# A change to a kernel

A Trainium2 kernel in raw Bass for eight cores. Each change is traced through the code before it is run; then its result is given, and at the end why.

## The inputs

From the reference program:

~~~python
kernel_name = 'mk_prb_d1_jaxref_1024_ab427d'
def setup_inputs(seed: int = 0):
    np.random.seed(seed)
    _w = jnp.asarray
    def _L0_attn_setup():
        import jax, jax.numpy as jnp
        import numpy as np
        import math
        D_MODEL = 1024
        EMB = 1024
        key = jax.random.key(seed)
        ks = jax.random.split(key, 9)
        s = 1.0 / math.sqrt(EMB)
        x = jax.random.normal(ks[0], (4, 2048, EMB), dtype=jnp.float32)
        W1 = jax.random.uniform(ks[1], (EMB, EMB), minval=-s, maxval=s)
        b1 = jax.random.uniform(ks[2], (EMB,), minval=-s, maxval=s)
        W2 = jax.random.uniform(ks[3], (EMB, EMB), minval=-s, maxval=s)
        b2 = jax.random.uniform(ks[4], (EMB,), minval=-s, maxval=s)
        W3 = jax.random.uniform(ks[5], (EMB, EMB), minval=-s, maxval=s)
        b3 = jax.random.uniform(ks[6], (EMB,), minval=-s, maxval=s)
        W4 = jax.random.uniform(ks[7], (EMB, EMB), minval=-s, maxval=s)
        b4 = jax.random.uniform(ks[8], (EMB,), minval=-s, maxval=s)
        return {'x': x, 'W1': W1, 'b1': b1, 'W2': W2, 'b2': b2, 'W3': W3, 'b3': b3, 'W4': W4, 'b4': b4}
    _L0_attn_in = _L0_attn_setup()
    def _L0_ffn_setup():
        import jax, jax.numpy as jnp
        import numpy as np
        OUT_FEATURES = 512
        IN_FEATURES = 512
        def _unfold_tt(G1, G2):
            W = jnp.einsum('abcd,cefg->abefdg', G1, G2)
            return W.reshape(OUT_FEATURES, IN_FEATURES)
        key = jax.random.key(seed)
        ks = jax.random.split(key, 5)
        std = np.sqrt(2.0 / IN_FEATURES).astype(np.float32)
        x = jax.random.normal(ks[0], (8, 4096, 2 * IN_FEATURES), dtype=jnp.float32)
        G1_R = jax.random.uniform(ks[1], (1, 32, 4, 32), jnp.float32, -std, std)
        G2_R = jax.random.uniform(ks[2], (4, 16, 1, 16), jnp.float32, -std, std)
        G1_I = jax.random.uniform(ks[3], (1, 32, 4, 32), jnp.float32, -std, std)
        G2_I = jax.random.uniform(ks[4], (4, 16, 1, 16), jnp.float32, -std, std)
        bias_real = jnp.zeros((OUT_FEATURES,), jnp.float32)
        bias_imag = jnp.zeros((OUT_FEATURES,), jnp.float32)
        return {'x': x, 'G1_R': G1_R, 'G2_R': G2_R, 'G1_I': G1_I, 'G2_I': G2_I, 'bias_real': bias_real, 'bias_imag': bias_imag}
    _L0_ffn_in = _L0_ffn_setup()
    _d = {
        "L0_attn_x": _L0_attn_in["x"],
        "L0_attn_W1": _L0_attn_in["W1"],
        "L0_attn_b1": _L0_attn_in["b1"],
        "L0_attn_W2": _L0_attn_in["W2"],
        "L0_attn_b2": _L0_attn_in["b2"],
        "L0_attn_W3": _L0_attn_in["W3"],
        "L0_attn_b3": _L0_attn_in["b3"],
        "L0_attn_W4": _L0_attn_in["W4"],
        "L0_attn_b4": _L0_attn_in["b4"],
        "L0_ffn_G1_R": _L0_ffn_in["G1_R"],
        "L0_ffn_G2_R": _L0_ffn_in["G2_R"],
        "L0_ffn_G1_I": _L0_ffn_in["G1_I"],
        "L0_ffn_G2_I": _L0_ffn_in["G2_I"],
        "L0_ffn_bias_real": _L0_ffn_in["bias_real"],
        "L0_ffn_bias_imag": _L0_ffn_in["bias_imag"],
    }
    _x0 = _d["L0_attn_x"]
    _d["L0_attn_x"] = jax.random.normal(jax.random.fold_in(jax.random.key(seed), 1), (8, 4096, 1024), dtype=_x0.dtype)
    del _x0
    return _d
~~~

## The kernel

This version passes the check below. Parts that the changes do not touch are left out, as marked.

~~~python
import numpy as np
import concourse.bass as bass
import concourse.mybir as mybir
from concourse.bass_utils import run_bass_kernel_spmd
from contextlib import ExitStack
F32 = mybir.dt.float32
BF16 = mybir.dt.bfloat16
AF = mybir.ActivationFunctionType
ALU = mybir.AluOpType
AX = mybir.AxisListType
D = 1024
NCORES = 8
SCALE = 0.03125
T = 4096
NT = T // 128
NTB = T // 512
NGRP = NT // 4
NP = NT // 2
NF1 = 28
AFOLD = 13
NPE = 8
def build_nc():
    nc = bass.Bass("TRN2", target_bir_lowering=False,
                   dynamic_dma_scratch_size=4096)
    x_d = nc.dram_tensor("x", [T, D], F32, kind="ExternalInput").ap()
    w1_d = nc.dram_tensor("W1", [D, D], F32, kind="ExternalInput").ap()
    b1_d = nc.dram_tensor("b1", [D], F32, kind="ExternalInput").ap()
    w2_d = nc.dram_tensor("W2", [D, D], F32, kind="ExternalInput").ap()
    b2_d = nc.dram_tensor("b2", [D], F32, kind="ExternalInput").ap()
    w3_d = nc.dram_tensor("W3", [D, D], F32, kind="ExternalInput").ap()
    b3_d = nc.dram_tensor("b3", [D], F32, kind="ExternalInput").ap()
    w4_d = nc.dram_tensor("W4", [D, D], F32, kind="ExternalInput").ap()
    b4_d = nc.dram_tensor("b4", [D], F32, kind="ExternalInput").ap()
    g1r_d = nc.dram_tensor("G1R", [1, 32, 4, 32], F32, kind="ExternalInput").ap()
    g2r_d = nc.dram_tensor("G2R", [4, 16, 1, 16], F32, kind="ExternalInput").ap()
    g1i_d = nc.dram_tensor("G1I", [1, 32, 4, 32], F32, kind="ExternalInput").ap()
    g2i_d = nc.dram_tensor("G2I", [4, 16, 1, 16], F32, kind="ExternalInput").ap()
    br_d = nc.dram_tensor("brl", [512], F32, kind="ExternalInput").ap()
    bi_d = nc.dram_tensor("bim", [512], F32, kind="ExternalInput").ap()
    out_d = nc.dram_tensor("out", [T, D], F32, kind="ExternalOutput").ap()
    y_d = nc.dram_tensor("y_scratch", [T, D], F32, kind="Internal").ap()
    q_d = nc.dram_tensor("q_scratch", [NGRP, 128, 4096], BF16, kind="Internal").ap()
    es = ExitStack()
    E = es.enter_context
    XT = E(nc.sbuf_tensor("XT", [128, 8, T], BF16))
    V = E(nc.sbuf_tensor("V", [128, NT, D], BF16))
    T1 = E(nc.sbuf_tensor("T1", [128, 16, 512], BF16))
    T2 = E(nc.sbuf_tensor("T2", [128, 16, 512], BF16))
    T4 = E(nc.sbuf_tensor("T4", [128, 16, 512], BF16))
    PT = E(nc.sbuf_tensor("PT", [128, 5, 16, 128], BF16))
    Et = E(nc.sbuf_tensor("Et", [128, 4096], BF16))
    gq = E(nc.sbuf_tensor("gq", [128, 2, 8, 128], BF16))
    y = E(nc.sbuf_tensor("y", [128, 2, D], F32))
    XS = E(nc.sbuf_tensor("XS", [128, 4, 128], BF16))
    XS2 = E(nc.sbuf_tensor("XS2", [128, 4, 128], BF16))
    b1c = E(nc.sbuf_tensor("b1c", [128, 8], BF16))
    cc = E(nc.sbuf_tensor("cc", [128, 9], F32))
    su = E(nc.sbuf_tensor("su", [128, 1], F32))
    rstd = E(nc.sbuf_tensor("rstd", [128, NT], F32))
    nmr = E(nc.sbuf_tensor("nmr", [128, NT], F32))
    c2 = E(nc.sbuf_tensor("c2", [128, NT], F32))
    rraw = E(nc.sbuf_tensor("rraw", [128, NT], F32))
    rrow = E(nc.sbuf_tensor("rrow", [128, NT], F32))
    mx8 = E(nc.sbuf_tensor("mx8", [128, 8], F32))
    mxv = E(nc.sbuf_tensor("mxv", [128, 1], F32))
    mxr = E(nc.sbuf_tensor("mxr", [128, 1], F32))
    ngm = E(nc.sbuf_tensor("ngm", [128, 2], F32))
    r4 = E(nc.sbuf_tensor("r4", [128, 2, 4], F32))
    fx = E(nc.sbuf_tensor("fx", [128, 1], F32))
    r2 = E(nc.sbuf_tensor("r2", [128, 2], F32))
    rsm = E(nc.sbuf_tensor("rsm", [128, 1], F32))
    rrv = E(nc.sbuf_tensor("rrv", [128, 2], F32))
    A = T4[:, :, :].rearrange("p k n -> p (k n)").rearrange("p (a n) -> p a n", a=8)
# ... lines 74 to 76 left out
    GT = (PT[:, 0:2, :, :].rearrange("p s a n -> p (s a n)")
# ... lines 78 to 82 left out
    cb = t1f[:, 2048:3072]
    ub = t1f[:, 3072:4096]
    xg = [t1f[:, 0:1024], t1f[:, 1024:2048], y[:, 0, :], Et[:, 2048:4096].bitcast(F32)]
    stage4 = [y[:, 0, :], y[:, 1, :], t1f[:, 0:1024], t1f[:, 1024:2048]]
    xsum = [XS, XS2]
# ... lines 88 to 105 left out
           for ri in range(2)]
    g2e = [aflat[0:64, 1024 + 128 * ri:1152 + 128 * ri].rearrange("p (d g) -> p d g", d=8)
           for ri in range(2)]
    g1x = [Wf[:, :, 1024 + 256 * ri:1280 + 256 * ri].bitcast(F32)
           .rearrange("p q (b c) -> p q b c", b=32) for ri in range(2)]
    g2x = [gq[:, 0, ri, :].bitcast(F32).rearrange("p (c e) -> p c e", c=4)
           for ri in range(2)]
    identF = aflat[:, 2432:2560]
    g1n = [aflat[:, 2560 + 32 * ri:2592 + 32 * ri] for ri in range(2)]
    g2n = [aflat[0:64, 2624 + 16 * ri:2640 + 16 * ri] for ri in range(2)]
    bn8 = aflat[0:24, 2656:2784]
    gtf = gtflat.bitcast(F32)
    wacc, wtmp = [gtf[:, 1024 * v:1024 * (v + 1)]
                  .rearrange("p (q b e) -> p q b e", q=2, b=32) for v in range(2)]
    rep = ub.bitcast(BF16).rearrange("p (s j n) -> p s j n", s=2, j=8)
    b2rep = rep[:, 0]
    b3rep = rep[:, 1]
    ring = E(nc.psum_tensor("ring", [128, 2048], F32))
    po = E(nc.psum_tensor("po", [128, 1024], F32))
    pf = E(nc.psum_tensor("pf", [128, 1024], F32))
    bank = [ring[:, 512 * b:512 * (b + 1)] for b in range(4)]
    pt = [bank[b].bitcast(BF16).rearrange("p (j n) -> p j n", j=8) for b in range(2)]
    big = [po, pf]
    obank = [po[:, 0:512], po[:, 512:1024], pf[:, 0:512], pf[:, 512:1024]]
    junk = T2[:, 14:16, :].rearrange("p k n -> p (k n)")
    R, W0, W1, W2 = obank
    b11, b12 = V[:, 0:16, 0:512], V[:, 0:16, 512:1024]
    b21, b22 = V[:, 16:32, 0:512], V[:, 16:32, 512:1024]
    fold = ([(m, 0) for m in range(4)] + [(8, 0)] + [(m, 0) for m in range(4, 8)]
            + [(8, 1)] + [(m, 1) for m in range(8)])
    gps = [bank[2], bank[3]]
    g2ps = [bank[2][:, 0:64], bank[2][:, 64:128]]
    bps = bank[2][:, 128:152]
    def sem(name):
        return E(nc.semaphore(name))
    s_gtp, s_w3tp, s_w34m = sem("gtp"), sem("w3tp"), sem("w34m")
    s_xtp, s_vmm, s_w2tp = sem("xtp"), sem("vmm"), sem("w2tp")
    s_cm, s_am, s_ubm = sem("cm"), sem("am"), sem("ubm")
    s_gmm, s_smm, s_vp = sem("gmm"), sem("smm"), sem("vp")
    s_k1, s_k2, s_k3 = sem("k1"), sem("k2"), sem("k3")
    s_pt = [sem("pt0"), sem("pt1")]
    s_idf, s_g1e, s_rep, s_cbe = sem("idf"), sem("g1e"), sem("rep"), sem("cbe")
    s_wdv = sem("wdv")
    s_bns, s_bna, s_vep, s_nmr = sem("bns"), sem("bna"), sem("vep"), sem("nmr")
    s_c, s_ub, s_su, s_c2 = sem("c"), sem("ub"), sem("su"), sem("c2")
    s_rraw, s_rrow = sem("rraw"), sem("rrow")
    s_add1, s_add2, s_add3 = sem("add1"), sem("add2"), sem("add3")
    s_t3, s_t2 = sem("t3"), sem("t2")
    s_smx, s_mxv, s_mxr, s_ngm = sem("smx"), sem("mxv"), sem("mxr"), sem("ngm")
    s_r2, s_rs, s_rr, s_fr, s_nrm = sem("r2"), sem("rs"), sem("rr"), sem("fr"), sem("nrm")
    s_s1, s_s2, s_s3, s_s4 = sem("s1"), sem("s2"), sem("s3"), sem("s4")
    s_ya, s_yb, s_yc, s_yd = sem("ya"), sem("yb"), sem("yc"), sem("yd")
    s_ye, s_yf, s_yh = sem("ye"), sem("yf"), sem("yh")
    s_g2e, s_g1x, s_g2x = sem("g2e"), sem("g1x"), sem("g2x")
    s_ln, s_rstd, s_w34e = sem("ln"), sem("rstd"), sem("w34e")
    s_vev, s_ae, s_gev, s_exp, s_f = sem("vev"), sem("ae"), sem("gev"), sem("exp"), sem("f")
    s_id, s_lnap, s_wsum, s_cba = sem("id"), sem("lnap"), sem("wsum"), sem("cba")
    s_xs, s_t1, s_t4 = sem("xs"), sem("t1"), sem("t4")
    d_g1 = [sem("d_g1r"), sem("d_g1i")]
    d_g2, d_bb, d_bc = sem("d_g2"), sem("d_bb"), sem("d_bc")
    d_w1t = [sem(f"d_w1t{k}") for k in range(4)]
    d_w2 = [sem(f"d_w2{k}") for k in range(4)]
    d_w1 = [sem(f"d_w1{k}") for k in range(4)]
    d_w4a = [sem(f"d_w4a{k}") for k in range(4)]
    d_w4b = sem("d_w4b")
    d_w3 = [sem(f"d_w3{k}") for k in range(8)]
    d_xg = [sem(f"d_xg{k}") for k in range(4)]
    d_xt = [sem("d_xt0"), sem("d_xt1")]
    d_xs = [sem(f"d_xs{k}") for k in range(4)]
    d_ys = [sem(f"d_ys{k}") for k in range(4)]
    d_qs = sem("d_qs")
# ... lines 177 to 180 left out
    def step_groups(k):
        w2 = [("w2", k - 1)] if 1 <= k < 9 else []
        return ([("xn", k + 2)] if k + 2 < NPE else []) + w2
    groups = ([("w3", m) for m in range(8)] + [("xn", 0), ("xn", 1)]
              + [g for k in range(NT) for g in step_groups(k)])
    seq = {g: q for q, g in enumerate(groups)}
    def turned(k):
        if k < NPE:
            q = seq["xn", k]
            return s_pt[q % 2], q // 2 + 1
        return d_xt[k % 2], 16 * ((k - NPE) // 2 + 1)
    def rows(k):
        return slice(k * 128, (k + 1) * 128)
    def sb(i):
        return i % 4 if i < NF1 else i % 2
    def fills(i):
        return i // 4 + 1 if i < NF1 else NF1 // 4 + (i - NF1) // 2 + 1
    def stage(i):
        return stage4[sb(i)]
    def sync_program(e):
        for ri, g1 in enumerate((g1r_d, g1i_d)):
            e.dma_start(g1n[ri], bass.AP(g1.tensor, 0, [[32, 128], [1, 32]])
                        ).then_inc(d_g1[ri], 16)
        e.wait_ge(d_w4b, 16)
        for k in range(4):
            e.dma_start(xg[k], x_d[rows(k), :]).then_inc(d_xg[k], 16)
        for k in range(NT):
            e.wait_ge(s_lnap, k + 1)
            if k >= NPE:
                if k == 24:
                    e.wait_ge(s_am, 16)
                e.dma_start_transpose(XT[:, :, rows(k)], xnn[k % 2]).then_inc(d_xt[k % 2], 16)
            if k + 4 < NT:
                e.dma_start(xg[k % 4], x_d[rows(k + 4), :]).then_inc(d_xg[k % 4], 16)
            if k in (11, 13, 15, 17):
                p = (k - 11) // 2
                if p == 0:
                    e.wait_ge(s_w2tp, 8)
                e.wait_ge(d_w1[p], 16)
                for m in (2 * p, 2 * p + 1):
                    e.dma_start_transpose(W1T[:, :, rows(m)], W1raw[:, m, :]
                                          ).then_inc(d_w1t[p], 16)
            if k == 22:
                e.dma_start(b4_in, bass.AP(b4_d.tensor, 0, [[0, 128], [1, 1024]])
                            ).then_inc(d_bb, 16)
            elif k == 27:
                e.wait_ge(s_cbe, 1)
                e.dma_start(bias_in[:, 0:512], bass.AP(br_d.tensor, 0, [[0, 128], [1, 512]])
                            ).then_inc(d_bb, 16)
                e.dma_start(bias_in[:, 512:1024], bass.AP(bi_d.tensor, 0, [[0, 128], [1, 512]])
                            ).then_inc(d_bb, 16)
        def load_x(i):
            e.dma_start(stage(i), x_d[rows(i), :]).then_inc(d_xs[sb(i)], 16)
        def store_y(i):
            e.wait_ge(s_add3, i + 1)
            e.dma_start(y_d[rows(i), :], stage(i)).then_inc(d_ys[sb(i)], 16)
        def stored(i):
            e.wait_ge(d_ys[sb(i)], 16 * fills(i))
        def load_q(t):
            e.dma_start(gq[:, t % 2, :, :].rearrange("p c n -> p (c n)"),
                        q_d[t // 4][:, 1024 * (t % 4):1024 * (t % 4 + 1)]
                        ).then_inc(d_q[t % 2], 16)
        def load_y(t):
            e.dma_start(y[:, t % 2, :], y_d[rows(t), :]).then_inc(d_y[t % 2], 16)
        def turn_p(t, h):
            p, q = divmod(t, 2)
            e.wait_ge(s_nrm, 2 * t + h + 1)
            if p == 0:
                if q == 0:
                    e.wait_ge(d_qs, 16 * (NGRP - 1))
                else:
                    e.wait_ge(s_k3, NT)
            else:
                e.wait_ge(s_vp, 7 * (p - 1) + (3, 4, 5, 7)[2 * q + h])
            e.dma_start_transpose(PT[:, 2 * q + h, :, :], Et[:, 2048 * h:2048 * (h + 1)]
                                  ).then_inc(d_p[2 * q + h], 16)
        e.wait_ge(s_lnap, NT)
        load_x(0)
        load_x(2)
        load_x(3)
        e.wait_ge(s_cbe, 2)
        load_x(1)
        e.wait_ge(d_qs, 16)
        load_q(0)
        load_q(1)
        for i in range(NF1):
            store_y(i)
            if i >= 1 and i + 3 < NF1 + 2:
                stored(i - 1)
                load_x(i + 3)
        for p in range(NP + 1):
            m = p - 1
            if m >= 1:
                e.wait_ge(d_out[0], 16 * m)
            if m >= 0:
                if m == 0:
                    stored(NT - 2)
                load_y(2 * m)
                if m >= 1:
                    e.wait_ge(s_yh, m)
                    e.dma_start(out_d[rows(2 * m - 1), :], y[:, 1, :]).then_inc(d_out[1], 16)
                    e.wait_ge(d_out[1], 16 * m)
                else:
                    stored(NT - 1)
                load_y(2 * m + 1)
            if p < NP:
                if p == 0:
                    store_y(NF1)
                    stored(NF1)
                    load_x(NF1 + 2)
                e.wait_ge(s_smm, NTB * (2 * p) + NTB)
                if p + 1 < NP:
                    load_q(2 * p + 2)
                if p == 0:
                    store_y(NF1 + 1)
                turn_p(2 * p, 0)
                turn_p(2 * p, 1)
                if p == 0:
                    stored(NF1 + 1)
                    load_x(NF1 + 3)
                    store_y(NF1 + 2)
                e.wait_ge(s_smm, NTB * (2 * p + 1) + NTB)
                if p + 1 < NP:
                    load_q(2 * p + 3)
                if p == 0:
                    store_y(NF1 + 3)
            if p == NP - 1:
                turn_p(2 * p + 1, 0)
# ... lines 309 to 321 left out
    def gpsimd_program(e):
        def load_pair(dst, src, k, done):
            e.dma_start(dst[:, 2 * k:2 * k + 2, :],
                        src[256 * k:256 * (k + 1), :]
                        .rearrange("(c p) n -> p c n", p=128)).then_inc(done, 16)
        def load_row(m):
            e.dma_start(W3raw[:, m, :], w3_d[rows(m), :]).then_inc(d_w3[m], 16)
# ... lines 329 to 345 left out
        def ln_apply(k):
            e.wait_ge(s_nmr, k + 1)
            if k >= NPE + 2:
                e.wait_ge(d_xt[k % 2], 16 * ((k - NPE) // 2))
            elif k >= 2:
                e.wait_ge(s_xtp, k - 1)
            e.tensor_scalar(xnn[k % 2], xg[k % 4], rstd[:, k:k + 1], nmr[:, k:k + 1],
                            ALU.mult, ALU.add).then_inc(s_lnap, 1)
        for k in range(NT):
            ln_apply(k)
            if k in (1, 2):
                load_pair(W2raw, w2_d, k + 1, d_w2[k + 1])
            elif k in (4, 5, 6, 7):
                if k == 4:
                    e.wait_ge(s_gtp, 4)
# ... lines 361 to 363 left out
        e.tensor_tensor(Wf[:, :, 1024:1536], Wf[:, :, 0:512], Wf[:, :, 512:1024],
                        ALU.add).then_inc(s_wsum, 1)
        e.wait_ge(s_wsum, 1)
        e.tensor_tensor(Wf[:, :, 512:1024], Wf[:, :, 512:1024], Wf[:, :, 0:512],
                        ALU.subtract).then_inc(s_wsum, 1)
        def x_sum(i):
            if i == 0:
                e.wait_ge(s_vmm, NT)
            elif i >= 2:
                e.wait_ge(s_k1, i - 1)
            e.tensor_tensor(xsum[i % 2][:, :, :], XT[:, 0:4, rows(i)], XT[:, 4:8, rows(i)],
                            ALU.add).then_inc(s_xs, 1)
        def t4_part(c):
            ks = slice(4 * c, 4 * c + 4)
            e.tensor_tensor(T4[:, ks, :], b21[:, ks, :], T2[:, ks, :], ALU.subtract
                            ).then_inc(s_t4, 1)
        def t1_part(c):
            ks = slice(4 * c, 4 * c + 4)
            e.tensor_tensor(T1[:, ks, :], b22[:, ks, :], T2[:, ks, :], ALU.subtract
                            ).then_inc(s_t1, 1)
        e.wait_ge(s_cbe, 2)
        x_sum(0)
        for i in range(NT):
            if i + 1 < NT:
                x_sum(i + 1)
            e.wait_ge(s_rraw, i + 1)
            e.tensor_tensor(stage(i), stage(i), cb, ALU.add).then_inc(s_cba, 1)
        e.wait_ge(s_cba, NT)
        e.wait_ge(s_rraw, NT)
        e.wait_ge(s_t2, 4)
        for c in (2, 3):
            t1_part(c)
        e.wait_ge(d_qs, 16 * NGRP)
        for c in (0, 1):
            t1_part(c)
        for c in range(4):
            t4_part(c)
    def vector_program(e):
        def stats(k):
            s = k % 4
            e.wait_ge(d_xg[k % 4], 16 * (k // 4 + 1))
            e.bn_stats(bn6[:, s, 0:6], xg[k % 4][:, 0:512]).then_inc(s_bns, 1)
            e.bn_stats(bn6[:, s, 6:12], xg[k % 4][:, 512:1024]).then_inc(s_bns, 1)
            e.wait_ge(s_bns, 2 * k + 2)
            e.bn_aggr(bn2[:, s, :], bn6[:, s, :]).then_inc(s_bna, 1)
            e.wait_ge(s_bna, k + 1)
            e.tensor_scalar_add(vep[:, s, :], bn2[:, s, 1:2], 1e-5).then_inc(s_vep, 1)
        def shift(k):
            e.wait_ge(s_rstd, k + 1)
            e.tensor_scalar(nmr[:, k:k + 1], bn2[:, k % 4, 0:1], rstd[:, k:k + 1], -1.0,
                            ALU.mult, ALU.mult).then_inc(s_nmr, 1)
        def evict_group(g):
            kind, n = g
            if seq[g] % 2:
                return
            e.wait_ge({"w3": s_w3tp, "xn": s_xtp, "w2": s_w2tp}[kind], n + 1)
            dst = {"w3": W3T, "xn": XT, "w2": W2T}[kind]
            e.tensor_copy(dst[:, :, rows(n)], pt[0]).then_inc(s_pt[0], 1)
        def step(k):
            if k + 3 < NT:
                shift(k + 3)
            for g in step_groups(k):
                evict_group(g)
            if k + 4 < NT:
                stats(k + 4)
        def weight_op(n):
            chunk, i = divmod(n, 7)
            ri, qp = divmod(chunk, 2)
            ws = [128, 2, 32, 16]
            qs = slice(2 * qp, 2 * qp + 2)
            if n:
                e.wait_ge(s_wdv, n)
            if i == 0 or i % 2 == 1:
                c = (i + 1) // 2
                e.tensor_tensor(wtmp if i else wacc,
                                g1x[ri][:, qs, :, c].unsqueeze(3).broadcast_to(ws),
                                g2x[ri][:, c, :].unsqueeze(1).unsqueeze(1).broadcast_to(ws),
                                ALU.mult).then_inc(s_wdv, 1)
            else:
                dst = (Wf[:, qs, 512 * ri:512 * (ri + 1)]
                       .rearrange("p q (b e) -> p q b e", b=32))
                e.tensor_tensor(dst if i == 6 else wacc, wacc, wtmp, ALU.add
                                ).then_inc(s_wdv, 1)
        e.wait_ge(s_id, 2)
        e.tensor_copy(identF, ident[:, :]).then_inc(s_idf, 1)
        for ri in range(2):
            e.wait_ge(d_g1[ri], 16)
            e.tensor_copy(g1e[ri], g1n[ri].rearrange("p (q d) -> p q d", q=4)
                          .unsqueeze(3).broadcast_to([128, 4, 8, 16])).then_inc(s_g1e, 1)
        evict_group(("w3", 0))
        evict_group(("w3", 2))
# ... lines 455 to 468 left out
        evict_group(("w3", 6))
        stats(0)
        stats(1)
        shift(0)
        stats(2)
        shift(1)
        evict_group(("xn", 0))
        shift(2)
        stats(3)
        for k in range(NT):
            step(k)
            if k == 10:
                e.wait_ge(s_cm, 1)
                e.tensor_copy(cc[:, :], bank[2][:, 0:9]).then_inc(s_c, 1)
            if 10 <= k < 17:
                weight_op(2 * k - 13)
                weight_op(2 * k - 12)
            elif 17 <= k < 24:
                weight_op(k + 4)
            if k == AFOLD + 8:
                for h in range(2):
                    e.wait_ge(s_ubm, 2)
                    e.tensor_copy(ub[:, 512 * h:512 * (h + 1)], bank[2 + h]).then_inc(s_ub, 1)
                e.wait_ge(s_ub, 2)
                e.reduce_sum(su[:, :], ub[:, :], axis=AX.X).then_inc(s_su, 1)
            if k == 24:
                e.wait_ge(d_bb, 16)
                e.wait_ge(s_w34e, 10)
                e.tensor_add(cb[:, :], cb[:, :], b4_in).then_inc(s_cbe, 1)
            elif k == 28:
                e.wait_ge(d_bb, 48)
                e.wait_ge(s_cbe, 1)
                e.tensor_add(cb[:, :], cb[:, :], bias_in).then_inc(s_cbe, 1)
        e.wait_ge(s_su, 1)
        e.wait_ge(s_nmr, NT)
        e.tensor_scalar(c2[:, :], nmr[:, :], su[:, 0:1], cc[:, 8:9],
                        ALU.mult, ALU.add).then_inc(s_c2, 1)
        def row_const(i):
            e.wait_ge(d_xs[sb(i)], 16 * fills(i))
            if i == 0:
                e.wait_ge(s_vev, NT)
                e.wait_ge(s_c2, 1)
            e.scalar_tensor_tensor(junk, stage(i), 1.0, ub, ALU.mult, ALU.mult,
                                   accum_out=rraw[:, i:i + 1]).then_inc(s_rraw, 1)
            e.wait_ge(s_rraw, i + 1)
            e.tensor_scalar(rrow[:, i:i + 1], rraw[:, i:i + 1], rstd[:, i:i + 1],
                            c2[:, i:i + 1], ALU.mult, ALU.add).then_inc(s_rrow, 1)
        def layer_adds(i):
            st = stage(i)
            e.wait_ge(s_cba, i + 1)
            e.wait_ge(s_k2, i + 1)
            e.tensor_add(st[:, 512:1024], st[:, 512:1024], obank[0]).then_inc(s_add2, 1)
            e.wait_ge(s_k1, i + 1)
            e.wait_ge(s_add2, i + 1)
            both = st.rearrange("p (h n) -> p h n", h=2)
            e.tensor_add(both, both, obank[1].unsqueeze(1).broadcast_to([128, 2, 512])
                         ).then_inc(s_add1, 1)
            e.wait_ge(s_k3, i + 1)
            e.wait_ge(s_add1, i + 1)
            e.tensor_sub(st[:, 0:512], st[:, 0:512], obank[2]).then_inc(s_add3, 1)
        def t3_part(c):
            ks = slice(4 * c, 4 * c + 4)
            e.tensor_sub(b12[:, ks, :], b22[:, ks, :], b12[:, ks, :]).then_inc(s_t3, 1)
        def t2_part(c):
            ks = slice(4 * c, 4 * c + 4)
            e.wait_ge(s_t3, c + 1)
            e.tensor_add(T2[:, ks, :], b12[:, ks, :], b11[:, ks, :]).then_inc(s_t2, 1)
        row_const(0)
        for i in range(NF1):
            if i + 1 < NF1:
                row_const(i + 1)
            layer_adds(i)
        def block_max(t, b):
            e.wait_ge(s_smm, NTB * t + b + 1)
            e.reduce_max(mx8[:, b:b + 1], bank[b % 4], axis=AX.X).then_inc(s_smx, 1)
        def running_max(t, h):
            n = 2 * t + h
            e.wait_ge(s_smx, NTB * t + 4 * h + 4)
            e.reduce_max(mxv[:, :], mx8[:, 0:4 * h + 4], axis=AX.X).then_inc(s_mxv, 1)
            e.wait_ge(s_mxv, n + 1)
            e.wait_ge(s_rrow, t + 1)
            e.tensor_scalar_add(mxr[:, :], mxv[:, :], rrow[:, t:t + 1]).then_inc(s_mxr, 1)
            e.wait_ge(s_mxr, n + 1)
            if t >= 1 and h == 0:
                e.wait_ge(s_f, t)
            e.tensor_scalar(ngm[:, h:h + 1], mxr[:, :], rrow[:, t:t + 1], -SCALE,
                            ALU.subtract, ALU.mult).then_inc(s_ngm, 1)
        def normalize(t):
            rt = r4[:, t % 2, :]
            e.wait_ge(s_exp, 4 * t + 4)
            e.reduce_sum(r2[:, :], rt.rearrange("p (h n) -> p h n", h=2), axis=AX.X
                         ).then_inc(s_r2, 1)
            e.wait_ge(s_r2, t + 1)
            e.wait_ge(s_f, t + 1)
            e.tensor_scalar(rsm[:, :], r2[:, 0:1], fx[:, 0:1], r2[:, 1:2],
                            ALU.mult, ALU.add).then_inc(s_rs, 1)
            e.wait_ge(s_rs, t + 1)
            e.reciprocal(rrv[:, 1:2], rsm[:, :]).then_inc(s_rr, 1)
            e.wait_ge(s_rr, t + 1)
            e.tensor_scalar_mul(rrv[:, 0:1], rrv[:, 1:2], fx[:, 0:1]).then_inc(s_fr, 1)
            e.wait_ge(s_fr, t + 1)
            for h in range(2):
                hs = slice(2048 * h, 2048 * (h + 1))
                e.tensor_scalar_mul(Et[:, hs], Et[:, hs], rrv[:, h:h + 1]).then_inc(s_nrm, 1)
        slot = [PT[:, s, :, :].rearrange("p a n -> p (a n)") for s in range(5)]
        def sums_13(m):
            e.wait_ge(d_p[2], 16 * (m + 1))
            e.wait_ge(d_p[3], 16 * (m + 1))
            if m >= 1:
                e.wait_ge(s_vp, 7 * (m - 1) + 6)
            e.tensor_add(slot[4], slot[2], slot[3]).then_inc(s_s1, 1)
            e.wait_ge(d_p[0], 16 * (m + 1))
            e.tensor_sub(slot[2], slot[0], slot[2]).then_inc(s_s3, 1)
        def sum_2(m):
            e.wait_ge(s_s1, m + 1)
            e.wait_ge(s_vp, 7 * m + 1)
            e.tensor_sub(slot[0], slot[4], slot[0]).then_inc(s_s2, 1)
        def sum_4(m):
            e.wait_ge(s_s2, m + 1)
            e.wait_ge(d_p[1], 16 * (m + 1))
            e.wait_ge(s_vp, 7 * m + 2)
            e.tensor_sub(slot[1], slot[1], slot[0]).then_inc(s_s4, 1)
        y11, y12 = y[:, 0, 0:512], y[:, 0, 512:1024]
        y21, y22 = y[:, 1, 0:512], y[:, 1, 512:1024]
        def add_p1(m):
            e.wait_ge(d_y[0], 16 * (m + 1))
            e.wait_ge(s_vp, 7 * m + 1)
            e.tensor_add(y11, y11, R).then_inc(s_ya, 1)
        def add_p2(m):
            e.wait_ge(s_vp, 7 * m + 2)
            e.wait_ge(s_ya, m + 1)
            e.tensor_add(y11, y11, W0).then_inc(s_yb, 1)
        def add_p6(m):
            e.wait_ge(d_y[1], 16 * (m + 1))
            e.wait_ge(s_vp, 7 * m + 3)
            e.tensor_add(y21, y21, R).then_inc(s_yc, 1)
        def add_p3(m):
            e.wait_ge(s_vp, 7 * m + 4)
            e.tensor_add(y12, y12, W1).then_inc(s_yd, 1)
        def add_p7(m):
            e.wait_ge(s_vp, 7 * m + 5)
            e.tensor_add(y22, y22, W2).then_inc(s_ye, 1)
        def add_p5(m):
            e.wait_ge(s_vp, 7 * m + 6)
            e.wait_ge(s_yd, m + 1)
            e.wait_ge(s_ye, m + 1)
            e.tensor_add(y[:, :, 512:1024], y[:, :, 512:1024],
                         R.unsqueeze(1).broadcast_to([128, 2, 512])).then_inc(s_yf, 1)
        def add_p4(m):
            e.wait_ge(s_vp, 7 * m + 7)
            e.wait_ge(s_yc, m + 1)
            e.tensor_add(y21, y21, W2).then_inc(s_yh, 1)
        for p in range(NP):
            m = p - 1
            for s in range(4):
                t, h = 2 * p + s // 2, s % 2
                block_max(t, 4 * h)
                if p == 0:
                    t3_part(s)
                elif s == 0:
                    if m >= 1:
                        add_p4(m - 1)
                elif s == 2:
                    add_p6(m)
                elif s == 3:
                    add_p7(m)
                block_max(t, 4 * h + 1)
                block_max(t, 4 * h + 2)
                if p == 0:
                    row_const(NF1 + s)
                block_max(t, 4 * h + 3)
                running_max(t, h)
                if p == 0:
                    layer_adds(NF1 + s)
                    t2_part(s)
                elif s == 0:
                    sums_13(m)
                    add_p1(m)
                    sum_2(m)
                elif s == 1:
                    sum_4(m)
                    add_p2(m)
                elif s == 2:
                    add_p3(m)
                if h == 1:
                    normalize(t)
                if p >= 1 and s == 3:
                    add_p5(m)
        m = NP - 1
        add_p4(m - 1)
        sums_13(m)
        add_p1(m)
        sum_2(m)
        add_p2(m)
        sum_4(m)
# ... lines 664 to 668 left out
    def scalar_program(e):
        def ln_rstd(k):
            e.wait_ge(s_vep, k + 1)
            e.activation(sd1[:, k % 4, :], vep[:, k % 4, :], AF.Ln).then_inc(s_ln, 1)
            e.wait_ge(s_ln, k + 1)
            e.activation(rstd[:, k:k + 1], sd1[:, k % 4, :], AF.Exp,
                         scale=-0.5).then_inc(s_rstd, 1)
        def evict_group(g):
            kind, n = g
            if seq[g] % 2 == 0:
                return
            e.wait_ge({"w3": s_w3tp, "xn": s_xtp, "w2": s_w2tp}[kind], n + 1)
            dst = {"w3": W3T, "xn": XT, "w2": W2T}[kind]
            e.activation(dst[:, :, rows(n)], pt[1], AF.Identity).then_inc(s_pt[1], 1)
        def evict_v(k):
            e.wait_ge(s_vmm, k + 1)
            e.activation(V[:, k, :], big[(k + 1) % 2][:, :], AF.Identity).then_inc(s_vev, 1)
        def step(k):
            if k >= 1:
                evict_v(k - 1)
            for g in step_groups(k):
                evict_group(g)
            if AFOLD <= k < AFOLD + 8:
                for n in (2 * (k - AFOLD), 2 * (k - AFOLD) + 1):
                    e.wait_ge(s_am, n + 1)
                    e.activation(A[:, k - AFOLD, 512 * (n % 2):512 * (n % 2 + 1)],
                                 bank[2 + n % 2], AF.Identity).then_inc(s_ae, 1)
            if k + 4 < NT:
                ln_rstd(k + 4)
        def evict_chunk(n):
            g, c = divmod(n, 8)
            src = bank[c % 4] if g < NGRP - 1 else obank[3]
            dst = GT if g < NGRP - 1 else GT7
            e.wait_ge(s_gmm, n + 1)
            if n == 0:
                e.wait_ge(s_wdv, 28)
                e.wait_ge(s_c, 1)
            elif n == 8 * (NGRP - 1):
                for k in (NF1 - 2, NF1 - 1):
                    e.wait_ge(d_ys[sb(k)], 16 * fills(k))
            elif c == 0:
                e.wait_ge(d_qs, 16 * g)
            e.activation(dst[:, :, c, :], src.rearrange("p (t n) -> p t n", t=4),
# ... lines 712 to 715 left out
        def evict_w34(n0, n1):
            for n in range(n0, n1):
                m, h = fold[n]
                hs = slice(512 * h, 512 * (h + 1))
                e.wait_ge(s_w34m, n + 1)
                e.activation(W34[:, m, hs] if m < 8 else cb[:, hs], obank[n % 4],
                             AF.Identity).then_inc(s_w34e, 1)
        for ri, g2 in enumerate((g2r_d, g2i_d)):
# ... lines 724 to 760 left out
        for t in range(NT):
            for h in range(2):
# ... lines 763 to 765 left out
                e.wait_ge(s_ngm, n + 1)
                if t == 0 and h == 0:
                    e.wait_ge(d_xt[0], 16 * ((NT - NPE) // 2))
                    e.wait_ge(d_xt[1], 16 * ((NT - NPE) // 2))
                elif t >= 1:
                    e.wait_ge(d_p[2 * ((t - 1) % 2) + h], 16 * ((t - 1) // 2 + 1))
                for v in range(2):
                    a = 2048 * h + 1024 * v
                    e.activation(Et[:, a:a + 1024], ring[:, 1024 * v:1024 * (v + 1)], AF.Exp,
                                 bias=ngm[:, h:h + 1], scale=SCALE,
                                 accum_out=r4[:, t % 2, 2 * h + v:2 * h + v + 1]
                                 ).then_inc(s_exp, 1)
                if n < 4:
# ... lines 779 to 781 left out
    def tensor_program(e):
        def turn(g):
            kind, n = g
            q = seq[g]
            if kind == "xn":
                e.wait_ge(s_lnap, n + 1)
                src, done = xnn[n % 2], s_xtp
            else:
                d_w, raw, done = {"w3": (d_w3[n], W3raw, s_w3tp),
                                  "w2": (d_w2[n // 2], W2raw, s_w2tp)}[kind]
# ... lines 792 to 798 left out
        def v_half(k, h):
            if h == 0:
                e.wait_ge(*turned(k))
                if k == 0:
                    e.wait_ge(s_w34e, 18)
                else:
                    e.wait_ge(s_vev, k - 1)
            for j in range(8):
# ... lines 807 to 811 left out
        def g_chunk(n):
            g, c = divmod(n, 8)
            if n == 0:
# ... lines 815 to 817 left out
                e.wait_ge(s_ub, 2)
            elif g == NGRP - 1:
                e.wait_ge(s_gev, n)
            elif n >= 4:
                e.wait_ge(s_gev, n - 3)
            for k in range(8):
                mm = e.matmul(bank[c % 4] if g < NGRP - 1 else obank[3], A[:, k, rows(c)],
                              XT[:, k, g * 512:(g + 1) * 512],
                              start=(k == 0), stop=(k == 7))
# ... lines 827 to 857 left out
        def fold34(n0, n1):
            for n in range(n0, n1):
# ... lines 860 to 862 left out
                if m < 8:
                    e.wait_ge(s_pt[m % 2], m // 2 + 1)
                else:
                    e.wait_ge(s_rep, 3)
                e.wait_ge(s_w34e, n - 3)
                for j in range(8):
                    mm = e.matmul(obank[n % 4],
                                  W3T[:, j, rows(m)] if m < 8 else b3rep[:, j, :],
                                  W4half[h][:, j, :], start=(j == 0), stop=(j == 7))
                mm.then_inc(s_w34m, 1)
# ... lines 873 to 884 left out
        def small_c():
            for b in range(2):
                e.wait_ge(s_pt[b], (len(groups) - 1 - b) // 2 + 1)
            for m in range(8):
                for j in range(8):
                    e.matmul(bank[2][:, m:m + 1], W2T[:, j, rows(m)], b1c[:, j:j + 1],
                             start=(j == 0), stop=(j == 7))
            for j in range(8):
                mm = e.matmul(bank[2][:, 8:9], b2rep[:, j, :], b1c[:, j:j + 1],
                              start=(j == 0), stop=(j == 7))
            mm.then_inc(s_cm, 1)
        def a_block(m):
            e.wait_ge(d_w1t[m // 2], 32)
            for h in range(2):
                if m >= 1:
                    e.wait_ge(s_ae, 2 * m + h - 1)
                elif h == 0:
                    e.wait_ge(s_c, 1)
                for j in range(8):
                    mm = e.matmul(bank[2 + h], W1T[:, j, rows(m)],
                                  W2T[:, j, h * 512:(h + 1) * 512],
                                  start=(j == 0), stop=(j == 7))
                mm.then_inc(s_am, 1)
        def u_row():
            for h in range(2):
                e.wait_ge(s_ae, 15 + h)
                for j in range(8):
                    mm = e.matmul(bank[2 + h], b2rep[:, j, :],
                                  W1T[:, j, h * 512:(h + 1) * 512],
                                  start=(j == 0), stop=(j == 7))
                mm.then_inc(s_ubm, 1)
        def layer(i):
            if i == 0:
                e.wait_ge(s_wsum, 2)
                e.wait_ge(s_vev, NT)
            else:
                e.wait_ge(s_add2, i)
            for c in range(4):
# ... lines 923 to 938 left out
        for k in range(NT - 1):
# ... lines 940 to 948 left out
            if k == 9:
                small_c()
            elif k == AFOLD + 7:
                u_row()
        v_half(NT - 1, 0)
        v_half(NT - 1, 1)
        done = 0
        for n in range(8, 8 * (NGRP - 1)):
            g_chunk(n)
            while (n - 7) * NF1 >= (done + 1) * 8 * (NGRP - 2):
                layer(done)
                done += 1
        def scores(t, h):
            if h == 0:
                e.wait_ge(d_q[t % 2], 16 * (t // 2 + 1))
            n = 2 * t + h
            for b in range(4):
                if b % 2 == 0:
                    if n >= 1:
                        e.wait_ge(s_exp, 2 * (n - 1) + b // 2 + 1)
                    elif b == 0:
                        e.wait_ge(s_gev, 8 * (NGRP - 1))
                tb = 4 * h + b
                for c in range(8):
                    mm = e.matmul(bank[b], gq[:, t % 2, c, :],
                                  XT[:, c, tb * 512:(tb + 1) * 512],
                                  start=(c == 0), stop=(c == 7))
                mm.then_inc(s_smm, 1)
        def values(m, n0, n1):
            for n in range(n0, n1):
                k, j = divmod(n, 16)
                if j == 0:
                    if k == 0:
                        e.wait_ge(d_p[0], 16 * (m + 1))
                        if m == 0:
                            e.wait_ge(s_rraw, NT)
                            e.wait_ge(s_add3, NT)
                        else:
                            e.wait_ge(s_yf, m)
                    elif k == 1:
                        e.wait_ge(d_p[1], 16 * (m + 1))
                        if m >= 1:
                            e.wait_ge(s_yb, m)
                    elif k == 2:
                        if m == 0:
                            e.wait_ge(s_t2, 4)
                        e.wait_ge(s_s2, m + 1)
                        e.wait_ge(s_ya, m + 1)
                    elif k == 3:
                        e.wait_ge(s_s4, m + 1)
                        if m >= 1:
                            e.wait_ge(s_yd, m)
                    elif k == 4:
                        e.wait_ge(s_s3, m + 1)
                        if m >= 1:
                            e.wait_ge(s_yh, m)
                    elif k == 5:
                        if m == 0:
                            e.wait_ge(s_t1, 4)
                        e.wait_ge(s_s1, m + 1)
                        e.wait_ge(s_yc, m + 1)
                    else:
                        if m == 0:
                            e.wait_ge(s_t4, 4)
# ... lines 1013 to 1016 left out
                right = (b11, b21, T2, b22, b12, T1, T4)[k][:, j, :]
                mm = e.matmul(ps, left, right, start=(j == 0 and k in (0, 1, 3, 4)),
                              stop=(j == 15), skip_group_check=(k in (2, 5, 6)))
                if j == 15:
                    mm.then_inc(s_vp, 1)
        for p in range(NP):
            for s in range(4):
                scores(2 * p + s // 2, s % 2)
                if p == 0:
                    g_chunk(8 * (NGRP - 1) + 2 * s)
                    layer(NF1 + s)
                    g_chunk(8 * (NGRP - 1) + 2 * s + 1)
                elif p < NP - 1:
                    values(p - 1, 28 * s, 28 * s + 28)
                else:
                    values(p - 1, 21 * s, 21 * s + 21 if s < 3 else 112)
        values(NP - 1, 0, 112)
    with nc.Block() as block:
# ... lines 1035 to 1064 left out
~~~

## The check

Each version is built for the chip and then run in the instruction-level simulator with its race detector on. The run must end, and the outputs must be finite and agree with the reference within bounds. A version can fail by a data race, a semaphore race, a deadlock, NaN or inf, wrong values, a read of memory that it has not written, or a refusal by the build. The simulator fills memory that was never written with NaN and refuses most reads of bytes that still belong to an earlier tile.

## Change 1, to the kernel above

~~~diff
--- before.py
+++ after.py
@@ -17,6 +17,7 @@
 NGRP = NT // 4
 NP = NT // 2
 NF1 = 28
+NR = 25
 AFOLD = 13
 NPE = 8
 def build_nc():
@@ -128,6 +129,7 @@
     big = [po, pf]
     obank = [po[:, 0:512], po[:, 512:1024], pf[:, 0:512], pf[:, 512:1024]]
     junk = T2[:, 14:16, :].rearrange("p k n -> p (k n)")
+    junk_ln = gq[:, 1, :, :].rearrange("p c n -> p (c n)")
     R, W0, W1, W2 = obank
     b11, b12 = V[:, 0:16, 0:512], V[:, 0:16, 512:1024]
     b21, b22 = V[:, 16:32, 0:512], V[:, 16:32, 512:1024]
@@ -148,7 +150,7 @@
     s_wdv = sem("wdv")
     s_bns, s_bna, s_vep, s_nmr = sem("bns"), sem("bna"), sem("vep"), sem("nmr")
     s_c, s_ub, s_su, s_c2 = sem("c"), sem("ub"), sem("su"), sem("c2")
-    s_rraw, s_rrow = sem("rraw"), sem("rrow")
+    s_rln, s_rraw, s_rrow = sem("rln"), sem("rraw"), sem("rrow")
     s_add1, s_add2, s_add3 = sem("add1"), sem("add2"), sem("add3")
     s_t3, s_t2 = sem("t3"), sem("t2")
     s_smx, s_mxv, s_mxr, s_ngm = sem("smx"), sem("mxv"), sem("mxr"), sem("ngm")
@@ -211,6 +213,8 @@
                     e.wait_ge(s_am, 16)
                 e.dma_start_transpose(XT[:, :, rows(k)], xnn[k % 2]).then_inc(d_xt[k % 2], 16)
             if k + 4 < NT:
+                if k >= NR:
+                    e.wait_ge(s_rln, k - NR + 1)
                 e.dma_start(xg[k % 4], x_d[rows(k + 4), :]).then_inc(d_xg[k % 4], 16)
             if k in (11, 13, 15, 17):
                 p = (k - 11) // 2
@@ -255,6 +259,7 @@
             e.dma_start_transpose(PT[:, 2 * q + h, :, :], Et[:, 2048 * h:2048 * (h + 1)]
                                   ).then_inc(d_p[2 * q + h], 16)
         e.wait_ge(s_lnap, NT)
+        e.wait_ge(s_rln, NT - NR)
         load_x(0)
         load_x(2)
         load_x(3)
@@ -386,10 +391,13 @@
         for i in range(NT):
             if i + 1 < NT:
                 x_sum(i + 1)
-            e.wait_ge(s_rraw, i + 1)
+            if i < NR:
+                e.wait_ge(s_rraw, i + 1)
+            else:
+                e.wait_ge(d_xs[sb(i)], 16 * fills(i))
             e.tensor_tensor(stage(i), stage(i), cb, ALU.add).then_inc(s_cba, 1)
         e.wait_ge(s_cba, NT)
-        e.wait_ge(s_rraw, NT)
+        e.wait_ge(s_rraw, NR)
         e.wait_ge(s_t2, 4)
         for c in (2, 3):
             t1_part(c)
@@ -426,6 +434,11 @@
                 evict_group(g)
             if k + 4 < NT:
                 stats(k + 4)
+        def row_const_ln(i):
+            if i > NR:
+                e.wait_ge(s_rln, i - NR)
+            e.scalar_tensor_tensor(junk_ln, xg[i % 4], 1.0, ub, ALU.mult, ALU.mult,
+                                   accum_out=rraw[:, i:i + 1]).then_inc(s_rln, 1)
         def weight_op(n):
             chunk, i = divmod(n, 7)
             ri, qp = divmod(chunk, 2)
@@ -491,6 +504,8 @@
                     e.tensor_copy(ub[:, 512 * h:512 * (h + 1)], bank[2 + h]).then_inc(s_ub, 1)
                 e.wait_ge(s_ub, 2)
                 e.reduce_sum(su[:, :], ub[:, :], axis=AX.X).then_inc(s_su, 1)
+            if NR <= k + 4 < NT:
+                row_const_ln(k + 4)
             if k == 24:
                 e.wait_ge(d_bb, 16)
                 e.wait_ge(s_w34e, 10)
@@ -508,11 +523,16 @@
             if i == 0:
                 e.wait_ge(s_vev, NT)
                 e.wait_ge(s_c2, 1)
+            else:
+                e.wait_ge(s_rraw, i)
             e.scalar_tensor_tensor(junk, stage(i), 1.0, ub, ALU.mult, ALU.mult,
                                    accum_out=rraw[:, i:i + 1]).then_inc(s_rraw, 1)
-            e.wait_ge(s_rraw, i + 1)
-            e.tensor_scalar(rrow[:, i:i + 1], rraw[:, i:i + 1], rstd[:, i:i + 1],
-                            c2[:, i:i + 1], ALU.mult, ALU.add).then_inc(s_rrow, 1)
+        def row_finish():
+            e.wait_ge(s_rln, NT - NR)
+            e.wait_ge(s_rraw, NR)
+            e.tensor_mul(rrow[:, :], rraw[:, :], rstd[:, :]).then_inc(s_rrow, 1)
+            e.wait_ge(s_rrow, 1)
+            e.tensor_add(rrow[:, :], rrow[:, :], c2[:, :]).then_inc(s_rrow, 1)
         def layer_adds(i):
             st = stage(i)
             e.wait_ge(s_cba, i + 1)
@@ -535,9 +555,12 @@
             e.tensor_add(T2[:, ks, :], b12[:, ks, :], b11[:, ks, :]).then_inc(s_t2, 1)
         row_const(0)
         for i in range(NF1):
-            if i + 1 < NF1:
+            if i + 1 < NR:
                 row_const(i + 1)
             layer_adds(i)
+            if i % 6 == 5:
+                t3_part(i // 6)
+        row_finish()
         def block_max(t, b):
             e.wait_ge(s_smm, NTB * t + b + 1)
             e.reduce_max(mx8[:, b:b + 1], bank[b % 4], axis=AX.X).then_inc(s_smx, 1)
@@ -546,7 +569,7 @@
             e.wait_ge(s_smx, NTB * t + 4 * h + 4)
             e.reduce_max(mxv[:, :], mx8[:, 0:4 * h + 4], axis=AX.X).then_inc(s_mxv, 1)
             e.wait_ge(s_mxv, n + 1)
-            e.wait_ge(s_rrow, t + 1)
+            e.wait_ge(s_rrow, 2)
             e.tensor_scalar_add(mxr[:, :], mxv[:, :], rrow[:, t:t + 1]).then_inc(s_mxr, 1)
             e.wait_ge(s_mxr, n + 1)
             if t >= 1 and h == 0:
@@ -623,19 +646,15 @@
             for s in range(4):
                 t, h = 2 * p + s // 2, s % 2
                 block_max(t, 4 * h)
-                if p == 0:
-                    t3_part(s)
-                elif s == 0:
+                if s == 0:
                     if m >= 1:
                         add_p4(m - 1)
-                elif s == 2:
+                elif p >= 1 and s == 2:
                     add_p6(m)
-                elif s == 3:
+                elif p >= 1 and s == 3:
                     add_p7(m)
                 block_max(t, 4 * h + 1)
                 block_max(t, 4 * h + 2)
-                if p == 0:
-                    row_const(NF1 + s)
                 block_max(t, 4 * h + 3)
                 running_max(t, h)
                 if p == 0:
@@ -981,7 +1000,7 @@
                     if k == 0:
                         e.wait_ge(d_p[0], 16 * (m + 1))
                         if m == 0:
-                            e.wait_ge(s_rraw, NT)
+                            e.wait_ge(s_rraw, NR)
                             e.wait_ge(s_add3, NT)
                         else:
                             e.wait_ge(s_yf, m)
~~~

### Trace

1. The diff, in order.
 - `NR = 25`: new constant.
 - `junk_ln = gq[:, 1, :, :]`: 1024 bf16 per partition, aliasing the second q buffer.
 - New semaphore `s_rln`.
 - Sync, LN loop: a wait on `s_rln` before refilling `xg[k % 4]` when k >= 25, and a wait for 7 before the first `load_x`.
 - Gpsimd: the cb add waits `s_rraw` for i < 25, otherwise `d_xs`; the gate before T1 becomes `s_rraw >= 25`.
 - Vector: new `row_const_ln(i)`, called when 25 <= k+4 < 32. `row_const` waits on `s_rraw, i` and loses its tensor_scalar. New `row_finish` writes `rrow` whole, so `s_rrow` ends at 2.
 - Vector: `row_const` stops at 24, `t3_part` moves into the layer loop, and `running_max` waits `s_rrow` 2. The p == 0 branches change.
 - Tensor: `values` waits `s_rraw` NR.

2. Trips of `row_const_ln`. Calls fall at k = 21..27 for i = 25..31, which is seven increments, equal to `NT - NR` = 7. The first call is at k = 21 = AFOLD + 8. The block that copies `ub` precedes it in the loop body and has `e.wait_ge(s_ub, 2)` before `reduce_sum`, so `ub` has landed before it is read. Later calls are on the same engine after that wait.

3. Is `xg[i % 4]` filled when it is read? `step(k)` ends with `stats(k + 4)`, which does `e.wait_ge(d_xg[k % 4], 16 * (k // 4 + 1))` for row i. For i = 25 that is `d_xg[1]` at 112, the seventh load of slot 1 (rows 1, 5, ..., 25). The call follows in the same queue, so the read has its data. Gpsimd's `ln_apply(i)` also only reads that slot.

4. Is the slot overwritten too early? Sync at k issues row k+4 into `xg[k % 4]`, which holds row k.
 - k = 24 overwrites row 24, which no LN row product reads.
 - k = 25, 26, 27 overwrite rows 25, 26, 27 and wait `s_rln` for 1, 2, 3. Row k is increment k - 24, so the value is exact.
 - Rows 28..31 stay until `load_x(0)` (y slot 0, holding row 30), `load_x(2)` and `load_x(3)` (t1f, holding rows 28 and 29). `e.wait_ge(s_rln, NT - NR)` stands before all of them.
 - Row 31 sits in the upper half of `Et`. The first exp needs `s_ngm`, after `row_finish`, which waits `s_rln` 7.

5. Can the new sync wait close a cycle? Sync at k = 25 needs vector step 21, which needs `s_ubm` 2 from `u_row` at tensor k = 20. That needs `s_ae` 16 and turned rows up to 20, all issued by sync before k = 25. Vector step 24 does `stats(28)`, loaded at sync k = 24 without an `s_rln` wait. Vector step 25 does `stats(29)`, which needs `s_rln` 1, already produced at step 21. Vector k = 28 waits `d_bb` 48, issued at sync k = 27 after `s_rln` 3, produced at step 23. No cycle.

6. Who else uses `gq[:, 1]`? The printed users are `g2x`, in `gq[:, 0, ri, :]` only, and `load_q(1)`, which follows the sync wait for `s_rln` 7. Nothing reads `junk_ln`. Aliases such as `xnn`, `bn6`, `vep`, `b4_in` are defined in left-out lines and are not guessed at. Printed hints place some elsewhere: the first exp into `Et` waits on both `d_xt` totals, which fits `xnn` in `Et`, and `load_x(1)` alone waits `s_cbe` 2, which fits the bias input in `y[:, 1]`. Repeated writes to `junk_ln` are ordered by `e.wait_ge(s_rln, i - NR)`.

7. Operand legality. The product takes `xg` in fp32, `ub` in fp32, a bf16 output of 1024 elements and an fp32 `accum_out` column: the types of the old call. All inputs start at partition 0, so the Trainium skill's warning about two SBUF inputs starting in different quadrants does not apply. No allocation is added.

8. `row_const` for i = 0..24. `row_const(0)` is followed by i + 1 < 25 in the loop, so 24 more calls give `s_rraw` = 25. The new `e.wait_ge(s_rraw, i)` orders the `junk` writes. `junk` is T2 rows 14..15, later rewritten by `t2_part(3)`; `row_finish` waits `s_rraw` 25 before that.

9. `row_finish`. The Trainium skill states that the DRAIN after every Vector instruction does not make a Vector read after a Vector write safe, and that a semaphore removes the stale read. The multiply waits `s_rln` 7 and `s_rraw` 25, so all 32 columns of `rraw` are written. `rstd` is covered since `shift` waits `s_rstd` for each row. The add waits `s_rrow` 1 before rereading `rrow`; `c2` was covered by `s_c2` in `row_const(0)`. `running_max` waits 2, and every printed wait on `s_rrow` matches. The result is rraw * rstd + c2, as before.

10. Gpsimd cb add for i >= 25. The old wait covered both the load and the Vector read of `stage(i)`. For 25..31 no Vector read of the raw stage remains. i = 25 waits `d_xs[1]` at 112 (rows 1..25, seven loads). i = 28 waits `d_xs[0]` at 16 * 8, i = 30 at 16 * 9, i = 31 `d_xs[1]` at 144. Slot 0 receives rows 0, 4, ..., 24, 28, 30: nine loads. The next load in a slot follows `stored`, hence `s_add3`, hence `s_cba`, so no later increment can meet an earlier wait.

11. T1 over `cb` and `ub`. `t1_part` for c = 2, 3 covers t1f 2048:4096. Readers of `ub` are `row_const` (waited by `s_rraw` 25) and `row_const_ln`. The latter's completion reaches gpsimd by `s_rln` 7, `load_x`, `d_xs`, `row_const`, `s_rraw`. `cb` readers end at `s_cba` NT. Parts c = 0, 1 keep their `d_qs` wait.

12. `t3_part` moved early. `i % 6 == 5` within 0..27 gives i = 5, 11, 17, 23, so parts 0..3, four increments. It rewrites `b12` from `b22`; both are complete because `row_const(0)` waits `s_vev` NT. Does anything still need the old `b12`? `t2_part` uses the new one, as it did before, under `s_t3`. `t1_part` and `t4_part` read `b22` and `b21`. Printed matmuls in the `g_chunk` stretch read A and XT; the body of `layer` is partly left out, and its waits on `s_wsum` and `s_xs`-fed sums point to `Wf` and `xsum`. PT slots 2 and 3 being held until `s_k3` NT fits `Wf` outside V. `values` reaches `b12` after `s_t2` 4, which follows `s_t3`.

13. The p == 0 branches. With s == 0 and m = -1 the inner `if m >= 1` skips; s == 2 and 3 are guarded by `p >= 1`. Rows 28..31 no longer call `row_const`, yet `layer_adds` still waits `s_cba`, and gpsimd no longer waits for `s_rraw` 29..32, so those removed increments strand nobody. For p >= 1 the order is unchanged.

14. `values` with m = 0 waits `s_rraw` 25, a total that is reached, plus `s_add3` NT as before. `s_rraw` never exceeds 25, and every printed wait on it is at most 25.

15. Weighing: no printed line gives an unordered access, an unreachable count or a changed value. The riskiest access is the write of `junk_ln` into `gq[:, 1]` during the LN loop, closed against `load_q(1)` by `e.wait_ge(s_rln, NT - NR)`; the left-out aliases are the residual doubt. The forecast is that the version passes.

Verdict before the run: it passes the check (chance of passing: 88 in 100).

### Result

The version passed the check. It also gave the right result on a Trainium2 chip.

## Why change 1 passed

A near version failed with a data race:

~~~text
RaceCondition: Single-core race (core 0)
WRITE(T2) without proper synchronization with prior op WRITE(T2) which is DVE instruction #223, but this WRITE is only synchronized with DVE instructions through #222.
Prior Instruction I-1351 : DVE TensorScalarPtr out=[dt.bfloat16@T2_set+7168:[[8192, 128], [1, 1024]], dt.float32@rraw_set:[[32, 128], [1, 1]]] in=[dt.float32@y_set:[[2048, 128], [1, 1024]], 1, dt.float32@T1_set+3072:[[4096, 128], [1, 1024]]] op0=AluOpType.mult reverse0=False op1=AluOpType.mult reverse1=False apply_transpose=False is_tensor_scalar_addr=False is_scalar_tensor_tensor=True is_tensor_tensor_scan=False negate_second_output=False  update:S[rraw]++1
[cut]
~~~

From that version to this one:

~~~diff
--- before.py
+++ after.py
@@ -436,4 +436,6 @@
                 stats(k + 4)
         def row_const_ln(i):
+            if i > NR:
+                e.wait_ge(s_rln, i - NR)
             e.scalar_tensor_tensor(junk_ln, xg[i % 4], 1.0, ub, ALU.mult, ALU.mult,
                                    accum_out=rraw[:, i:i + 1]).then_inc(s_rln, 1)
@@ -522,4 +524,6 @@
                 e.wait_ge(s_vev, NT)
                 e.wait_ge(s_c2, 1)
+            else:
+                e.wait_ge(s_rraw, i)
             e.scalar_tensor_tensor(junk, stage(i), 1.0, ub, ALU.mult, ALU.mult,
                                    accum_out=rraw[:, i:i + 1]).then_inc(s_rraw, 1)
@@ -643,12 +647,10 @@
                 t, h = 2 * p + s // 2, s % 2
                 block_max(t, 4 * h)
-                if p == 0:
-                    pass
-                elif s == 0:
+                if s == 0:
                     if m >= 1:
                         add_p4(m - 1)
-                elif s == 2:
+                elif p >= 1 and s == 2:
                     add_p6(m)
-                elif s == 3:
+                elif p >= 1 and s == 3:
                     add_p7(m)
                 block_max(t, 4 * h + 1)
~~~

The riskiest removal is the old pair in `row_const`: `e.wait_ge(s_rraw, i + 1)` and the tensor_scalar after it. In the passing kernel that wait also ordered each write of `junk` (T2 rows 14 and 15) before the next one. This version restores the order with the `else` branch, `e.wait_ge(s_rraw, i)`, placed before the next write.

The near version lacks that branch. Its message reports a WRITE of T2 against the prior T2 write I-1351, which reads y at offset 0 and adds into `rraw` at offset 0, as `row_const(0)` does. The second write is cut from the message. Of the printed writes of T2 that follow, only that of `row_const(1)`, called directly after, has no wait for a Vector instruction from I-1351 on. The queue was synchronized only through #222 and the prior op is #223. Later pairs have the `s_add2` and `s_add1` waits of `layer_adds` between them. The other two differences do not bear on this message: successive `junk_ln` writes already had the `s_bns` waits of `stats` between them, and the rewritten branches run the same calls for every p.

The deciding rule, that two Vector writes of the same bytes need synchronization between them (here a wait), comes from the message. The Trainium skill's VectorE page measures the same lack of ordering for a write followed by a read.

The new scratch in `gq[:, 1]` is safe because sync waits for `s_rln` 7, `NT - NR`, before `load_q(1)`. The waits of `row_finish` for both totals cover `rraw`.

The trace in hindsight. The deciding step is 8, which names the new wait as what orders the `junk` writes; the near version's message confirms it. Step 6 is false in "The printed users are `g2x`, in `gq[:, 0, ri, :]` only, and `load_q(1)`": the `scores` matmul also reads `gq[:, t % 2, c, :]`, and later `load_q` calls refill it. This does no harm, since those reads wait on `d_q`. Step 11 likewise leaves out readers in "Readers of `ub` are `row_const`" and `row_const_ln`: `reduce_sum` reads `ub` too, and printed matmuls read its bytes as `b2rep` and `b3rep`. This also does no harm, since Vector waits `s_su` before it writes `c2`, and those matmuls end before the `s_ubm` 2 that the copy into `ub` waits for. The other recounted numbers hold: seven `s_rln`, 25 `s_rraw`, 112 and 144 for `d_xs`. The aliases `xnn`, `bn6`, `vep` and `b4_in` (step 6) and `Wf` (step 12) rested on left-out lines and hints; the passing run settles that doubt for the simulator, and the result was also right on a chip.

To carry over. When an edit removes a wait together with the instruction that needed it, check whether that wait also kept successive Vector writes to a shared scratch buffer apart, and whether a new wait takes over.
